# A change to a kernel

A Trainium2 kernel in Tile for eight cores. Each change is traced through the code before it is run; then its result is given, and at the end why.

## The inputs

From the reference program:

~~~python
kernel_name = 'mk_xattn_ffn_d1_seqx_r4_ae4b90'
~~~

The reference program's inputs, by name, type and shape, before any split over the cores:

~~~text
x: bfloat16 [4, 512, 512]
ctx_512: bfloat16 [4, 512, 128]
L0_xattn_W0: bfloat16 [8, 128, 64]
L0_xattn_a_self0: bfloat16 [8, 64]
L0_xattn_a_neigh0: bfloat16 [8, 64]
L0_xattn_b0: bfloat16 [8, 64]
L0_xattn_W1: bfloat16 [8, 512, 64]
L0_xattn_a_self1: bfloat16 [8, 64]
L0_xattn_a_neigh1: bfloat16 [8, 64]
L0_xattn_b1: bfloat16 [8, 64]
L0_ffn_W1: bfloat16 [2048, 512]
L0_ffn_W2: bfloat16 [512, 2048]
~~~

## The kernel

This version passes the check below.

~~~python
from contextlib import ExitStack
from concourse import bass, mybir, masks
from concourse.libnrt import PhysicalAddress
from concourse.replica_groups import get_hbm_peer, logical_to_physical_core_id
from concourse.kernels.custom_comms.operand import get_peer_info
F32 = mybir.dt.float32
BF16 = mybir.dt.bfloat16
FP16 = mybir.dt.float16
U16 = mybir.dt.uint16
ALU = mybir.AluOpType
ACTF = mybir.ActivationFunctionType
AX = mybir.AxisListType
Pool = mybir.EngineType.Pool
H, FO, N, DFF = 8, 64, 512, 2048
MASK_VAL = -1.0e10
def input_shard_spec():
    return {
        "x": (("core_a", "core_b"), "hbm", None),
        "ctx_512": (("core_a", "core_b"), None, None),
        "L0_ffn_W1": (("core_a", "core_b", "hbm"), None),
        "L0_ffn_W2": (None, ("core_a", "core_b", "hbm")),
    }
def _rank_pa(arm, r):
    base = arm.logical - arm.logical % 8
    phys = logical_to_physical_core_id(base + r, arm.node_id_4)
    return PhysicalAddress.from_phys(phys, node_id=arm.node_id_4)
def kernel(tc, ins, outs):
    nc = tc.nc
    out = outs[0]
    x, ctx = ins["x"], ins["ctx_512"]
    W0, W1 = ins["L0_xattn_W0"], ins["L0_xattn_W1"]
    E = mybir.EngineType
    with ExitStack() as es:
        es.enter_context(tc.manual_schedule(engines={E.PE, E.Activation, E.DVE, E.Pool}))
        cst = es.enter_context(tc.sbuf_pool(name="cst", bufs=1))
        wk = es.enter_context(tc.sbuf_pool(name="wk", bufs=2))
        ps = es.enter_context(tc.psum_pool(name="ps", bufs=2))
        def misc(shape, dt, name, tag="misc"):
            return ps.tile(shape, dt, name=name, tag=tag, bufs=2 if tag in ("pt", "misc") else 1)
        xr = cst.tile([128, 2, 512], BF16, name="xr")
        cx = cst.tile([128, 4, 128], BF16, name="cx")
        w0 = cst.tile([128, H, FO], BF16, name="w0")
        w1 = cst.tile([128, 4, H, FO], BF16, name="w1")
        avec = [cst.tile([8, 128], BF16, name=f"avec{l}") for l in range(2)]
        brow = [cst.tile([1, 512], BF16, name=f"brow{l}") for l in range(2)]
        f1s = cst.tile([128, 2, 512], BF16, name="f1s")
        f2s = cst.tile([128, 4, 256], BF16, name="f2s")
        def load_a(eng, l, i):
            k = ("a_self", "a_neigh")[i] + str(l)
            eng.dma_start(out=avec[l][4 * i : 4 * i + 4, :], in_=ins["L0_xattn_" + k].rearrange("(k h) o -> k (h o)", k=4))
        def load_b(eng, l):
            eng.dma_start(out=brow[l][:], in_=ins[f"L0_xattn_b{l}"].rearrange("h o -> (h o)").unsqueeze(0))
        nc.sync.dma_start(out=w0[:], in_=W0.rearrange("h f o -> f h o"))
        load_a(nc.scalar, 0, 0)
        nc.sync.dma_start(out=cx[:], in_=ctx[0].rearrange("(t p) d -> p t d", p=128))
        load_a(nc.scalar, 0, 1)
        nc.sync.dma_start(out=xr[:], in_=x[0].rearrange("(t p) d -> p t d", p=128))
        for kt in range(4):
            nc.sync.dma_start(
                out=w1[:, kt], in_=W1[:, kt * 128 : (kt + 1) * 128, :].rearrange("h f o -> f h o")
            )
        load_b(nc.sync, 0)
        load_a(nc.sync, 1, 0)
        load_a(nc.sync, 1, 1)
        nc.sync.dma_start(out=f1s[:], in_=ins["L0_ffn_W1"].rearrange("(t p) d -> p t d", p=128))
        nc.sync.dma_start(out=f2s[:], in_=ins["L0_ffn_W2"].rearrange("(t p) f -> p t f", p=128))
        load_b(nc.sync, 1)
        sp_pid = nc.sync.partition_id()
        identf = cst.tile([128, 128], F32, name="identf")
        masks.make_identity(nc, identf[:])
        wz = cst.tile([128, 512], BF16, name="wz")
        nc.vector.memset(wz[:], 0.0)
        half = nc.vector.partition_id() & 1
        def warm(n, tag="misc"):
            w = misc([128, 512], F32, "warm", tag)
            for _ in range(n):
                nc.tensor.matmul(w[:], lhsT=wz[:, 0:128], rhs=wz[:], start=True, stop=True)
        warm(8)
        identb = cst.tile([128, 128], BF16, name="identb")
        nc.vector.tensor_copy(out=identb[:], in_=identf[:])
        nidentb = cst.tile([128, 128], BF16, name="nidentb")
        nc.vector.tensor_scalar_mul(out=nidentb[:], in0=identf[:], scalar1=-1.0)
        idq = identf[:].rearrange("p (q r) -> p r q", q=4)
        rowm = cst.tile([128, 4], F32, name="rowm")
        nc.vector.tensor_reduce(out=rowm[:], in_=idq[:, 0:4, :], axis=AX.X, op=ALU.add)
        mcN = cst.tile([128, 2], F32, name="mcN")
        nc.vector.tensor_add(out=mcN[:, 0:1], in0=rowm[:, 1:2], in1=rowm[:, 3:4])
        nc.vector.tensor_add(out=mcN[:, 1:2], in0=rowm[:, 0:1], in1=rowm[:, 2:3])
        nrowm = cst.tile([128, 4], F32, name="nrowm")
        nc.vector.tensor_scalar_mul(out=nrowm[:], in0=rowm[:], scalar1=-1.0)
        hmask = cst.tile([128, 4, H], F32, name="hmask")
        nc.gpsimd.memset(hmask[:], 0.0)
        for kb in range(4):
            for lo in (0, 64):
                h = 2 * kb + lo // 64
                nc.gpsimd.memset(hmask[lo : lo + 64, kb, h : h + 1], 1.0)
        phalf = cst.tile([128, 1], F32, name="phalf")
        nc.gpsimd.memset(phalf[:], 0.5)
        mhalf = cst.tile([128, 2], F32, name="mhalf")
        nc.gpsimd.memset(mhalf[:], -0.5)
        was = []
        for l in range(2):
            wa_ = cst.tile([128, (1, 4)[l], 4, 32], BF16, name=f"wa{l}")
            nc.gpsimd.memset(wa_[:], 0.0)
            was.append(wa_)
        onesrow = cst.tile([1, 128], BF16, name="onesrow")
        nc.gpsimd.memset(onesrow[:], 1.0)
        feats_ = []
        for l in range(2):
            ft = cst.tile([128, 4, H, FO + 1], BF16, name=f"feat{l}")
            nc.gpsimd.memset(ft[:, :, :, FO : FO + 1], 1.0)
            feats_.append(ft)
        onesf = cst.tile([128, 128], F32, name="onesf")
        nc.gpsimd.memset(onesf[:], 1.0)
        mone = cst.tile([128, 1], F32, name="mone")
        nc.gpsimd.memset(mone[:], -1.0)
        nmagic = cst.tile([128, 1], F32, name="nmagic")
        nc.gpsimd.memset(nmagic[:], -192.0)
        magic = cst.tile([128, 1], F32, name="magic")
        nc.gpsimd.memset(magic[:], 1536.0)
        identh = cst.tile([128, 128], FP16, name="identh")
        nc.gpsimd.tensor_copy(out=identh[:], in_=identf[:])
        psum_my = cst.tile([128, 2], F32, name="psum_my")
        psum_all = cst.tile([128, 8, 2], F32, name="psum_all")
        q1my = cst.tile([128, 4 * 256], BF16, name="q1my")
        q2my = cst.tile([128, 2 * 512], BF16, name="q2my")
        q1 = cst.tile([128, 8, 4 * 256], BF16, name="q1")
        q2 = cst.tile([128, 8, 2 * 512], BF16, name="q2")
        hT = [cst.tile([128, 4, 128], BF16, name=f"hT{t}") for t in range(4)]
        obuf = [cst.tile([128, 512], BF16, name=f"obuf{t}") for t in range(2)]
        gbuf = [cst.tile([128, 8, 512], BF16, name=f"gbuf{t}") for t in range(2)]
        cc = es.enter_context(
            tc.collective(
                replica_groups=[list(range(8))],
                shared_outs=[psum_all[:], q1[:], q2[:], hT[2][:], hT[3][:], gbuf[0][:], gbuf[1][:]],
                sems=8,
            )
        )
        s_sum, s_q1, s_q2, s_h0, s_h1, s_g0, s_g1, s_g2 = cc.sems
        st = wk.tile([128, 2, 6], F32, name="st")
        mv = cst.tile([128, 2, 2], F32, name="mv")
        ve = cst.tile([128, 2], F32, name="ve")
        rs = cst.tile([128, 2], F32, name="rs")
        nB = cst.tile([128, 2, 512], F32, name="nB")
        adj = cst.tile([128, 2, 512], F32, name="adj")
        def ln_stats(t):
            nc.vector.bn_stats(out=st[:, t, :], in_=xr[:, t, :])
        def ln_rs():
            for t in range(2):
                nc.vector.bn_aggr(out=mv[:, t, :], in_=st[:, t, :])
            nc.vector.tensor_scalar_add(out=ve[:], in0=mv[:, :, 1], scalar1=1e-5)
            nc.gpsimd.tensor_tensor(out=rs[:], in0=ve[:], in1=mhalf[:], op=ALU.pow)
        def mask_term(t):
            for hf in range(2):
                src = (half * 256) if hf == 0 else (256 - half * 256)
                nc.vector.tensor_scalar(
                    out=adj[:, t, hf * 256 : hf * 256 + 256], in0=xr[:, t, bass.ds(src, 256)],
                    scalar1=mv[:, t, 0:1], scalar2=rs[:, t : t + 1], op0=ALU.subtract, op1=ALU.mult,
                )
            nc.vector.tensor_scalar(
                out=nB[:, t, :], in0=adj[:, t, :], scalar1=1.0, scalar2=MASK_VAL,
                op0=ALU.subtract, op1=ALU.mult,
            )
        def amat_t(l):
            pa_ = misc([128, 8], BF16, "pa_", "av")
            nc.tensor.transpose(pa_[:], avec[l][:], identb[0:8, 0:8])
            return pa_
        def amat(l, pa_):
            acol = cst.tile([128, 8], F32, name=f"acol{l}")
            nc.vector.tensor_copy(out=acol[:], in_=pa_[:])
            a = cst.tile([128, 4, 2, H], BF16, name=f"amat{l}")
            for sn in range(2):
                nc.vector.scalar_tensor_tensor(
                    out=a[:, :, sn, :], in0=acol[:, 4 * sn : 4 * sn + 4].unsqueeze(2).to_broadcast([128, 4, H]),
                    scalar=(-1.0, 1.0)[sn], in1=hmask[:], op0=ALU.mult, op1=ALU.mult,
                )
            return a
        def fold_t(wblks, tag):
            pw = misc([128, len(wblks), 4, 128], BF16, "pw", tag)
            for i, w in enumerate(wblks):
                for b in range(4):
                    nc.tensor.transpose(pw[:, i, b, :], w[:, b * 128 : (b + 1) * 128], identb[:])
            return pw
        def fold_e(pw, n):
            wT = wk.tile([128, n, 4, 128], BF16, name="wT", tag=f"wT{n}")
            nc.scalar.copy(out=wT[:], in_=pw[:])
            return wT
        def fold_m(wT, n, a, tag):
            pf = misc([128, n, 2, H], F32, "pf", tag)
            for k in range(n):
                for kb in range(4):
                    nc.tensor.matmul(
                        pf[:, k].rearrange("p s h -> p (s h)"), lhsT=wT[:, k, kb, :],
                        rhs=a[:, kb].rearrange("p s h -> p (s h)"), start=(kb == 0), stop=(kb == 3),
                    )
            return pf
        def fold_w(l, k0, n, pf):
            for k in range(n):
                nc.vector.tensor_copy(
                    out=was[l][:, k0 + k, :, 0:4].rearrange("p q (g s) -> p s g q", s=2),
                    in_=pf[:, k].rearrange("p s (g q) -> p s g q", g=2),
                )
        cxT = cst.tile([128, 4, 128], BF16, name="cxT")
        pa0 = amat_t(0)
        pw0 = fold_t([w0[:].rearrange("p h o -> p (h o)")], "pp")
        amat0 = amat(0, pa0)
        wT0 = fold_e(pw0, 1)
        pc = misc([128, 4, 128], BF16, "pc", "misc")
        for jt in range(4):
            nc.tensor.transpose(pc[:, jt, :], cx[:, jt, :], identb[:])
        nc.vector.tensor_copy(out=cxT[:, 0:2, :], in_=pc[:, bass.ds(half * 2, 2), :])
        nc.vector.tensor_copy(out=cxT[:, 2:4, :], in_=pc[:, bass.ds(2 - half * 2, 2), :])
        pf0 = fold_m(wT0, 1, amat0, "pp")
        fold_w(0, 0, 1, pf0)
        warm(2, "misc")
        class Gat:
            def __init__(self, l, rowsT, wts):
                self.l, self.rowsT, self.wts, self.wa = l, rowsT, wts, was[l]
                self.kn = len(wts)
                self.feat = feats_[l]
                self.avt = {}
                self.sl = cst.tile([128, 2, 2, 128], BF16, name=f"sl{l}")
                self.nrow = cst.tile([128, 4, 128], BF16, name=f"nrow{l}")
            def rows_m(self, t0, t1, tag="misc", p=None):
                p = misc([128, t1 - t0, 128], F32, "prw", tag) if p is None else p
                for t in range(t0, t1):
                    for k in range(self.kn):
                        nc.tensor.matmul(
                            p[:, t - t0, :], lhsT=self.wa[:, k].rearrange("p q r -> p (q r)"), rhs=self.rowsT(t, k),
                            start=(k == 0), stop=(k == self.kn - 1),
                        )
                return t0, t1, p
            def rows_e(self, t0, t1, p):
                self.rows_n(t0, t1, p)
                if t0 < 2:
                    self.rows_s(t0, min(t1, 2), p)
            def rows_n(self, t0, t1, p):
                nc.scalar.activation(
                    out=self.nrow[:, t0:t1, :], in_=p[:, :, :], func=ACTF.Identity, scale=mcN[:, 0:1], bias=mcN[:, 1:2]
                )
            def rows_s(self, t0, te, p, o=0):
                for g in range(2):
                    nc.vector.tensor_scalar(
                        out=self.sl[:, g, t0:te, :], in0=p[:, o : o + te - t0, :], scalar1=rowm[:, 2 * g : 2 * g + 1],
                        scalar2=nrowm[:, 2 * g + 1 : 2 * g + 2], op0=ALU.mult, op1=ALU.add,
                    )
            def feats_m(self, jt, tag="misc", p=None):
                p = misc([128, 512], F32, "pft", tag) if p is None else p
                for k in range(self.kn):
                    nc.tensor.matmul(p[:, :], lhsT=self.rowsT(jt, k), rhs=self.wts[k], start=(k == 0), stop=False)
                nc.tensor.matmul(p[:, :], lhsT=onesrow[:], rhs=brow[self.l][:], start=False, stop=True)
                return jt, p
            def feats_e(self, jt, p):
                nc.scalar.copy(out=self.feat[:, jt, :, 0:FO], in_=p[:, :].rearrange("p (h o) -> p h o", h=H))
            def tmm(self, s):
                it, hp = s // 4, s % 4
                pt = ps.tile([128, 2, 512], F32, name="pt", tag="pt")
                for hh in range(2):
                    h = 2 * hp + hh
                    g, q = h // 4, h % 4
                    nc.tensor.matmul(
                        pt[:, hh, :], lhsT=self.sl[32 * q : 32 * q + 32, g, it, :],
                        rhs=self.nrow[32 * q : 32 * q + 32].rearrange("k a b -> k (a b)"), start=True, stop=True,
                    )
                return pt
            def relu(self, pt):
                lk = wk.tile([128, 2, 512], BF16, name="lk", tag="lk")
                nc.scalar.activation(out=lk[:], in_=pt[:], func=ACTF.Relu, scale=0.8)
                return lk
            def acc(self, pt, lk):
                for hh in range(2):
                    nc.tensor.matmul(pt[:, hh, :], lhsT=nidentb[:], rhs=lk[:, hh, :], start=False, stop=True, skip_group_check=True)
            def ttr(self, s, pt):
                e = wk.tile([128, 2, 512], F32, name="e", tag="e", bufs=3)
                mn = wk.tile([128, 2], F32, name="mn", tag="mn", bufs=4)
                for hh in range(2):
                    nc.vector.tensor_tensor_reduce(
                        out=e[:, hh, :], in0=nB[:, s // 4, :], in1=pt[:, hh, :], scale=1.0, scalar=3.0e38,
                        op0=ALU.add, op1=ALU.min, accum_out=mn[:, hh : hh + 1],
                    )
                return e, mn
            def sub(self, e, mn):
                d = wk.tile([128, 2, 512], F32, name="d", tag="d")
                for hh in range(2):
                    nc.gpsimd.tensor_scalar(
                        out=d[:, hh, :], in0=e[:, hh, :], scalar1=-1.0, scalar2=mn[:, hh : hh + 1],
                        op0=ALU.mult, op1=ALU.add,
                    )
                return d
            def exp(self, d):
                p = wk.tile([128, 2, 4, 128], BF16, name="p", tag="p")
                pf = p[:].rearrange("p a b c -> p a (b c)")
                if isinstance(d, tuple):
                    e, mn = d
                    for hh in range(2):
                        nc.scalar.activation(out=pf[:, hh], in_=e[:, hh, :], func=ACTF.Exp, scale=-1.0, bias=mn[:, hh : hh + 1])
                else:
                    nc.scalar.activation(out=pf, in_=d[:], func=ACTF.Exp)
                return p
            def trans(self, p, tag="pp", heads=(0, 1)):
                pp = misc([128, 2, 4, 128], BF16, "pp", tag)
                self.trans_h(pp, p, heads)
                return pp
            def trans_h(self, pp, p, heads):
                for hh in heads:
                    for jb in range(4):
                        nc.tensor.transpose(pp[:, hh, jb, :], p[:, hh, jb, :], identb[:])
            def evac(self, pp, act):
                pT = wk.tile([128, 2, 4, 128], BF16, name="pT", tag="pT", bufs=3)
                if act is None:
                    return pT
                if act:
                    nc.scalar.copy(out=pT[:], in_=pp[:])
                else:
                    nc.vector.tensor_copy(out=pT[:], in_=pp[:])
                return pT
            def av(self, s, pT, tag="av", heads=(0, 1)):
                it, hp = s // 4, s % 4
                if hp % 2 == 0:
                    self.avt[it, hp // 2] = misc([128, 4, FO + 1], F32, "avt", tag)
                for hh in heads:
                    h = 2 * hp + hh
                    for jb in range(4):
                        nc.tensor.matmul(
                            self.avt[it, hp // 2][:, h % 4, :], lhsT=pT[:, hh, jb, :], rhs=self.feat[:, jb, h, :],
                            start=(jb == 0), stop=(jb == 3),
                        )
            def epiA(self, it, g):
                a = self.avt.pop((it, g))
                rc = wk.tile([128, 4], F32, name="rc", tag="rc")
                v = wk.tile([128, 4, FO], F32, name="v", tag="v")
                nc.vector.reciprocal(out=rc[:], in_=a[:, :, FO])
                nc.vector.tensor_mul(
                    out=v[:], in0=a[:, :, 0:FO], in1=rc[:].unsqueeze(2).to_broadcast([128, 4, FO])
                )
                m = wk.tile([128, 256], F32, name="m", tag="m")
                nc.vector.tensor_scalar_min(out=m[:], in0=v[:].rearrange("p h o -> p (h o)"), scalar1=0.0)
                return it, g, v, m
            def epiB(self, it, g, v, m):
                nc.scalar.activation(out=m[:], in_=m[:], func=ACTF.Exp)
            def epiC(self, it, g, v, m):
                ho = wk.tile([128, 256], BF16 if self.l == 0 else F32, name="ho", tag=f"ho{self.l}")
                nc.vector.scalar_tensor_tensor(
                    out=ho[:], in0=m[:], scalar=-1.0, in1=v[:].rearrange("p h o -> p (h o)"), op0=ALU.add, op1=ALU.max
                )
                return it, g, ho
            def run(self, done, hooks, act_evac=()):
                P = 8
                pt, lk, dd, pp, tp, pT = {}, {}, {}, {}, {}, {}
                ep, nxt = None, []
                def hook(s, place):
                    for f in hooks.get((s, place), ()):
                        f()
                pt[0] = self.tmm(0)
                pt[1] = self.tmm(1)
                for s in range(-1, P - 1):
                    late, prev = [], nxt
                    nxt = []
                    lk[s + 1] = self.relu(pt[s + 1])
                    hook(s, "r")
                    if s == P - 2:
                        self.epiB(*ep)
                    if 0 <= s - 1:
                        pp[s - 1] = self.exp(dd.pop(s - 1))
                    hook(s, 0)
                    if 0 <= s - 2:
                        pT[s - 2] = self.evac(tp.pop(s - 2), (s - 2) in act_evac)
                    if s == P - 2:
                        late, nxt = done(*self.epiC(*ep))
                        ep = None
                    self.acc(pt[s + 1], lk.pop(s + 1))
                    em = self.ttr(s + 1, pt.pop(s + 1))
                    dd[s + 1] = em if s + 1 == P - 1 else self.sub(*em)
                    if 2 <= s + 2 < P:
                        pt[s + 2] = self.tmm(s + 2)
                    if 0 <= s - 2:
                        self.av(s - 2, pT.pop(s - 2))
                    if ep:
                        self.epiB(*ep)
                        late, nxt = done(*self.epiC(*ep))
                        ep = None
                    hook(s, 1)
                    for f in prev:
                        f()
                    hook(s, 2)
                    if 0 <= s - 1:
                        tp[s - 1] = self.trans(pp.pop(s - 1))
                    if 0 <= s - 2 and (s - 2) % 2 == 1:
                        ep = self.epiA((s - 2) // 4, ((s - 2) % 4) // 2)
                    for f in late:
                        f()
                    hook(s, 3)
                assert ep is None
                p6 = self.exp(dd.pop(6))
                p7 = self.exp(dd.pop(7))
                t6 = self.trans(p6, "misc")
                hook("d", 0)
                pT5 = self.evac(tp.pop(5), False)
                for f in nxt:
                    f()
                self.av(5, pT5)
                hook("d", 1)
                t7 = self.trans(p7)
                pT6 = self.evac(t6, False)
                hook("d", 2)
                pT7 = self.evac(t7, None)
                nc.vector.tensor_copy(out=pT7[:, 0], in_=t7[:, 0])
                nc.scalar.copy(out=pT7[:, 1], in_=t7[:, 1])
                hook("d", 3)
                ep = self.epiA(1, 0)
                hook("d", 4)
                self.av(6, pT6, "misc")
                self.av(7, pT7)
                self.epiB(*ep)
                hook("d", 5)
                ep2 = self.epiA(1, 1)
                c = self.epiC(*ep)
                self.epiB(*ep2)
                late, nxt = done(*c)
                hook("d", 6)
                for f in late:
                    f()
                c = self.epiC(*ep2)
                late2, nxt2 = done(*c)
                for f in nxt + late2 + nxt2:
                    f()
        box = {}
        def put(key, f, *a):
            def g():
                box[key] = f(*a)
            return g
        def put2(key, f, *a):
            def g(x):
                box[key] = f(x, *a)
            return g
        def use(key, f):
            def g():
                r = box.pop(key)
                f(*r) if isinstance(r, tuple) else f(r)
            return g
        g0 = Gat(0, lambda jt, k: cxT[:, jt, :], [w0[:].rearrange("p h o -> p (h o)")])
        r0 = g0.rows_m(0, 4, "pt")[2]
        w1f = [w1[:, k].rearrange("p h o -> p (h o)") for k in range(4)]
        pw01 = fold_t(w1f[0:2], "misc")
        nc.scalar.activation(
            out=g0.nrow[:, 0:2, :], in_=r0[:, 0:2, :], func=ACTF.Identity, scale=mcN[:, 0:1], bias=mcN[:, 1:2]
        )
        g0.rows_s(0, 1, r0)
        nc.vector.tensor_scalar(
            out=g0.nrow[:, 2:4, :], in0=r0[:, 2:4, :], scalar1=mcN[:, 0:1], scalar2=mcN[:, 1:2], op0=ALU.mult, op1=ALU.add
        )
        ln_stats(0)
        ln_stats(1)
        ln_rs()
        g0.rows_s(1, 2, r0, 1)
        mask_term(0)
        wmean = cst.tile([128, 2], F32, name="wmean")
        wscale = cst.tile([128, 2], F32, name="wscale")
        fws = (f1s[:].rearrange("p t d -> p (t d)"), f2s[:].rearrange("p t d -> p (t d)"))
        qw = [cst.tile([128, 1024], BF16, name=f"qw{i}") for i in range(2)]
        absw = [cst.tile([128, 1024], BF16, name=f"absw{i}") for i in range(2)]
        def abs_v(i):
            nc.vector.tensor_scalar(
                out=absw[i][:].bitcast(U16), in0=fws[i].bitcast(U16), scalar1=0x7FFF, scalar2=None, op0=ALU.bitwise_and
            )
        def abs_m():
            p = misc([128, 2], F32, "pabs")
            for i in range(2):
                for b in range(8):
                    nc.tensor.matmul(p[:, i : i + 1], lhsT=absw[i][:, b * 128 : (b + 1) * 128], rhs=feats_[0][:, 0, 0, FO : FO + 1], start=(b == 0), stop=(b == 7))
            return p
        def abs_e(p):
            nc.vector.tensor_copy(out=psum_my[:], in_=p[:])
        def gather_sums():
            inc = cc.remote_dma_broadcast_einops(
                psum_all[:], psum_my[:], remote_sem=s_sum, repeat="R p c -> S p R c"
            )
            cc.wait_inc(s_sum, inc, acquire=[psum_all[:]])
        def means_m():
            pt_ = misc([128, 16], F32, "pt_")
            nc.tensor.matmul(pt_[:], lhsT=onesf[:], rhs=psum_all[:].rearrange("p r c -> p (r c)"), start=True, stop=True)
            return pt_
        def means_e(pt_):
            nc.vector.tensor_reduce(out=wmean[:], in_=pt_[:].rearrange("p (r c) -> p c r", c=2), axis=AX.X, op=ALU.add)
            nc.vector.tensor_scalar(out=wmean[:], in0=wmean[:], scalar1=1.0 / (DFF * 512), scalar2=1e-5, op0=ALU.mult, op1=ALU.max)
            nc.vector.reciprocal(out=wscale[:], in_=wmean[:])
        def scale_w(i):
            nc.gpsimd.tensor_scalar(out=qw[i][:], in0=fws[i], scalar1=wscale[:, i : i + 1], scalar2=192.0, op0=ALU.mult, op1=ALU.add)
        def quant_c(i):
            nc.vector.tensor_scalar(out=qw[i][:], in0=qw[i][:], scalar1=191.0, scalar2=193.0, op0=ALU.max, op1=ALU.min)
        def quant_t(i, tag):
            pq = misc([128, 8, 128], BF16, "pq", tag)
            for b in range(8):
                o = (b % 2) * 512 + (b // 2) * 128 if i == 0 else (b % 4) * 256 + (b // 4) * 128
                nc.tensor.transpose(pq[:, b, :], qw[i][:, o : o + 128], identb[:])
            return i, pq
        def quant_e(i, pq):
            pqf = pq[:].rearrange("p a b -> p (a b)")
            if i == 0:
                nc.scalar.activation(out=q1my[:], in_=pqf, func=ACTF.Identity, bias=nmagic[:])
            else:
                nc.vector.tensor_scalar_add(out=q2my[:], in0=pqf, scalar1=-192.0)
        def send_w(i):
            full, sem = ((q1, s_q1), (q2, s_q2))[i]
            inc = cc.remote_dma_broadcast_einops(full[:], (q1my, q2my)[i][:], remote_sem=sem, repeat="R p c -> S p R c")
            cc.wait_inc(sem, inc, acquire=[full[:]])
        def pair_send(dst, src, sem):
            for arm in tc.SwitchCoreId([Pool], n=128):
                p = get_hbm_peer(arm.pa)
                cc.remote_dma(dst, src, remote_sem=sem, pid=p.peer_pid, routing_id=p.peer_routing_id, dma_engine_mask=p.peer_dma_mask)
            cc.wait_inc(sem, 16, acquire=[dst])
        def done0(it, g, ho):
            def late():
                ph = misc([128, 2, 128], BF16, "ph")
                for k in range(2):
                    nc.tensor.transpose(ph[:, k, :], ho[:, k * 128 : (k + 1) * 128], identb[:])
                box["ph", g] = ph
            def nxt():
                nc.vector.tensor_copy(out=hT[it][:, 2 * g : 2 * g + 2, :], in_=box.pop(("ph", g))[:])
                if g == 1:
                    pair_send(hT[2 + it][:], hT[it][:], (s_h0, s_h1)[it])
            return [late], [nxt]
        g1 = Gat(1, lambda jt, k: hT[jt][:, k, :], w1f)
        def f0m(j, tag="misc"):
            return put(("f0", j), g0.feats_m, j, tag)
        def f0e(j):
            return use(("f0", j), g0.feats_e)
        def drain0():
            X = ps.tile([128, 2, 512], F32, name="X", tag="pt")
            box["r02"] = [g1.rows_m(t, t + 1, p=X[:, 1, t * 128 : t * 128 + 128].unsqueeze(1)) for t in (0, 2)]
            box["fx"] = g1.feats_m(0, p=X[:, 0, :])
        def drain0_e():
            r0, r2 = box["r02"]
            g1.rows_n(*r0)
            g1.rows_n(*r2)
            g1.feats_e(*box.pop("fx"))
        amat1 = []
        f0m(0)()
        g0.run(
            done0,
            {
                (-1, "r"): [f0m(1, "av"), lambda: warm(1, "misc")],
                (-1, 1): [f0e(0), lambda: amat1.append(amat(1, amat_t(1)))],
                (0, "r"): [f0e(1), lambda: box.__setitem__("wT01", fold_e(pw01, 2))],
                (0, 1): [f0m(2), lambda: mask_term(1)],
                (0, 3): [f0m(3, "av")],
                (1, "r"): [f0e(2)],
                (1, 1): [f0e(3), use("wT01", lambda w: put("p01", fold_m, w, 2, amat1[0], "misc")())],
                (1, 3): [use("p01", lambda pf: fold_w(1, 0, 2, pf)), put("w23", fold_t, w1f[2:4], "misc")],
                (2, 1): [use("w23", put2("wT23", fold_e, 2)), lambda: abs_v(0), lambda: abs_v(1)],
                (2, 3): [use("wT23", lambda w: put("p23", fold_m, w, 2, amat1[0], "misc")()), put("abs", abs_m)],
                (3, 1): [use("p23", lambda pf: fold_w(1, 2, 2, pf)), use("abs", abs_e), gather_sums],
                (6, 1): [put("mean", means_m)],
                ("d", 0): [lambda: warm(2, "pt"), use("mean", means_e), lambda: scale_w(0), lambda: scale_w(1)],
                ("d", 4): [lambda: drain0()],
                ("d", 5): [lambda: warm(1, "av"), put("f2", g1.feats_m, 2, "pt")],
                ("d", 6): [lambda: drain0_e()],
            },
        )
        r1 = g1.rows_m(1, 2, "pp")
        g1.rows_s(0, 1, box.pop("r02")[0][2])
        g1.rows_n(*r1)
        use("f2", g1.feats_e)()
        warm(2, "misc")
        r3 = g1.rows_m(3, 4, "av")
        g1.rows_n(*r3)
        g1.rows_s(1, 2, r1[2])
        quant_c(0)
        quant_c(1)
        x1 = cst.tile([128, 2, 512], F32, name="x1")
        fs = [dict() for _ in range(2)]
        for it in range(2):
            for nm, w in (("st", 12), ("mx", 4), ("mv", 2), ("nm", 1), ("ve", 1), ("rs", 1), ("t2", 5),
                          ("tm", 1), ("sc", 1), ("bi", 1), ("dq", 1), ("ham", 8), ("hm", 1), ("sc2", 1), ("dq2", 1)):
                fs[it][nm] = cst.tile([128, w], F32, name=f"f{nm}{it}")
            fs[it]["xq"] = cst.tile([128, 512], FP16, name=f"xq{it}")
            fs[it]["xqT"] = cst.tile([128, 4, 128], BF16, name=f"xqT{it}")
            fs[it]["hs"] = cst.tile([128, DFF], F32, name=f"hs{it}")
            fs[it]["hq"] = cst.tile([128, DFF], FP16, name=f"hq{it}")
            fs[it]["hqT"] = cst.tile([128, 16, 128], BF16, name=f"hqT{it}")
        def done1(it, g, ho):
            f, o = fs[it], g * 256
            nc.vector.tensor_tensor_reduce(
                out=x1[:, it, o : o + 256], in0=xr[:, it, o : o + 256], in1=ho[:], scale=1.0, scalar=-3.0e38,
                op0=ALU.add, op1=ALU.max, accum_out=f["mx"][:, g : g + 1],
            )
            x_stats(it, g)
            if (it, g) != (1, 1):
                x_min(it, g)
            return [], []
        def x_stats(it, g):
            nc.vector.bn_stats(out=fs[it]["st"][:, 6 * g : 6 * g + 6], in_=x1[:, it, g * 256 : g * 256 + 256])
        def x_min(it, g):
            nc.vector.tensor_reduce(out=fs[it]["mx"][:, 2 + g : 3 + g], in_=x1[:, it, g * 256 : g * 256 + 256], axis=AX.X, op=ALU.min)
        CL = 1e-5 / 127.0
        def pre_a(it):
            f = fs[it]
            nc.vector.bn_aggr(out=f["mv"][:], in_=f["st"][:].rearrange("p (c s) -> p c s", s=6))
            nc.vector.tensor_scalar(out=f["ve"][:], in0=f["mv"][:, 1:2], scalar1=1e-5, scalar2=CL * CL, op0=ALU.add, op1=ALU.mult)
            nc.gpsimd.tensor_tensor(out=f["t2"][:, 4:5], in0=f["ve"][:], in1=phalf[:], op=ALU.pow)
        def pre_a2(it):
            f = fs[it]
            if it:
                x_min(it, 1)
            nc.vector.tensor_scalar(
                out=f["t2"][:, 0:4], in0=f["mx"][:], scalar1=f["mv"][:, 0:1], scalar2=1.0 / 127.0, op0=ALU.subtract, op1=ALU.mult
            )
            nc.vector.tensor_scalar_mul(out=f["nm"][:], in0=f["mv"][:, 0:1], scalar1=-1.0)
        def pre_b(it):
            f = fs[it]
            nc.vector.tensor_reduce(out=f["tm"][:], in_=f["t2"][:], axis=AX.X, op=ALU.max, apply_absolute_value=True)
        def pre_b2(it):
            f = fs[it]
            nc.vector.reciprocal(out=f["sc"][:], in_=f["tm"][:])
            nc.vector.tensor_scalar(out=f["bi"][:], in0=f["sc"][:], scalar1=f["nm"][:], scalar2=1536.0, op0=ALU.mult, op1=ALU.add)
        def pre_x(it):
            f = fs[it]
            if it:
                nc.vector.tensor_scalar(out=f["xq"][:], in0=x1[:, it, :], scalar1=f["sc"][:], scalar2=f["bi"][:], op0=ALU.mult, op1=ALU.add)
            else:
                nc.scalar.activation(out=f["xq"][:], in_=x1[:, it, :], func=ACTF.Identity, scale=f["sc"][:], bias=f["bi"][:])
        def pre_d(it):
            f = fs[it]
            e = nc.gpsimd
            e.tensor_tensor(out=f["rs"][:], in0=f["t2"][:, 4:5], in1=mone[:], op=ALU.pow)
            e.tensor_scalar(out=f["dq"][:], in0=f["tm"][:], scalar1=f["rs"][:], scalar2=wmean[:, 0:1], op0=ALU.mult, op1=ALU.mult)
            e.tensor_scalar(out=f["dq"][:], in0=f["dq"][:], scalar1=CL, scalar2=None, op0=ALU.mult)
        def pre_t(it):
            px = misc([128, 4, 128], FP16, "px")
            for k in range(4):
                nc.tensor.transpose(px[:, k, :], fs[it]["xq"][:, k * 128 : (k + 1) * 128], identh[:])
            return it, px
        def pre_e(it, px):
            nc.vector.tensor_scalar(out=fs[it]["xqT"][:], in0=px[:], scalar1=1536.0, scalar2=127.0, op0=ALU.subtract, op1=ALU.min)
        q1v = q1[:].rearrange("p r (k f) -> p r k f", k=4)
        def silu_table():
            t = wk.tile([128, 1], F32, name="tbl")
            nc.scalar.activation(out=t[:], in_=mone[:], func=ACTF.Silu)
        def up(it, c):
            f = fs[it]
            if it:
                p = misc([128, 512], F32, "pu", ("misc", "misc", "pp", "av")[c])
            else:
                if c % 2 == 0:
                    f["pm"] = ps.tile([128, 2, 512], F32, name="pm", tag="pt")
                p = f["pm"][:, c % 2, :]
            f["pm", c] = p
            for k in range(4):
                nc.tensor.matmul(p[:, :], lhsT=f["xqT"][:, k, :], rhs=q1v[:, 2 * c : 2 * c + 2, k, :], start=(k == 0), stop=(k == 3))
        def silu(it, c):
            f = fs[it]
            nc.scalar.activation(out=f["hs"][:, c * 512 : (c + 1) * 512], in_=f["pm", c][:, :], func=ACTF.Silu, scale=f["dq"][:])
        def absmax(it, c):
            f = fs[it]
            nc.vector.tensor_reduce(out=f["ham"][:, c : c + 1], in_=f["hs"][:, c * 512 : (c + 1) * 512], axis=AX.X, op=ALU.max, apply_absolute_value=True)
        def chain_a(it):
            f = fs[it]
            nc.vector.tensor_reduce(out=f["ham"][:, 4:5], in_=f["ham"][:, 0:3], axis=AX.X, op=ALU.max)
            nc.vector.tensor_scalar_max(out=f["ham"][:, 4:5], in0=f["ham"][:, 4:5], scalar1=1e-5)
        def chain_b(it):
            f = fs[it]
            nc.vector.tensor_scalar(out=f["hm"][:], in0=f["ham"][:, 3:4], scalar1=f["ham"][:, 4:5], scalar2=1.0 / 127.0, op0=ALU.max, op1=ALU.mult)
            nc.vector.reciprocal(out=f["sc2"][:], in_=f["hm"][:])
        def requant(it, c, act):
            f = fs[it]
            o = slice(c * 512, (c + 1) * 512)
            if act:
                nc.scalar.activation(out=f["hq"][:, o], in_=f["hs"][:, o], func=ACTF.Identity, scale=f["sc2"][:], bias=magic[:])
            else:
                nc.vector.tensor_scalar(out=f["hq"][:, o], in0=f["hs"][:, o], scalar1=f["sc2"][:], scalar2=1536.0, op0=ALU.mult, op1=ALU.add)
        def down_t(it, c):
            f = fs[it]
            pg = misc([128, 4, 128], FP16, "pg", ("misc", "misc", "pp", "misc")[c])
            for b in range(4):
                nc.tensor.transpose(pg[:, b, :], f["hq"][:, (c * 4 + b) * 128 : (c * 4 + b + 1) * 128], identh[:])
            f["pg", c] = pg
        def down_e(it, c):
            f = fs[it]
            nc.vector.tensor_scalar(out=f["hqT"][:, c * 4 : c * 4 + 4, :], in0=f.pop(("pg", c))[:], scalar1=1536.0, scalar2=127.0, op0=ALU.subtract, op1=ALU.min)
        def down(it, c):
            f = fs[it]
            if c == 0:
                f["po"] = misc([128, 512], F32, "po", "pt")
            for lo, hi in ((0, 512),) if c < 3 or it == 0 else ((0, 256), (256, 512)):
                for b in range(4):
                    kk = c * 4 + b
                    nc.tensor.matmul(
                        f["po"][:, lo:hi], lhsT=f["hqT"][:, kk, :], rhs=q2[:, kk // 2, (kk % 2) * 512 + lo : (kk % 2) * 512 + hi],
                        start=(kk == 0), stop=(kk == 15), skip_group_check=True,
                    )
        def finish_d(it):
            f = fs[it]
            nc.vector.tensor_scalar(out=f["dq2"][:], in0=f["hm"][:], scalar1=wmean[:, 1:2], scalar2=None, op0=ALU.mult)
        def finish(it, lo, hi, sem):
            f = fs[it]
            nc.vector.scalar_tensor_tensor(out=obuf[it][:, lo:hi], in0=f["po"][:, lo:hi], scalar=f["dq2"][:], in1=x1[:, it, lo:hi], op0=ALU.mult, op1=ALU.add)
            dst = gbuf[it][:, :, lo:hi]
            for arm in tc.SwitchCoreId([Pool], n=256):
                r = arm.logical % 8
                if r == 0:
                    tot = sum(get_peer_info(_rank_pa(arm, k), arm.pa).peer_dma_mask.bit_count() for k in range(1, 8))
                    cc.wait_inc(sem, tot, acquire=[dst])
                else:
                    p = get_peer_info(arm.pa, _rank_pa(arm, 0))
                    cc.remote_dma(dst[:, r, :], obuf[it][:, lo:hi], remote_sem=sem, pid=p.peer_pid, routing_id=p.peer_routing_id, dma_engine_mask=p.peer_dma_mask)
            of = out.rearrange("b (u t p) d -> t p (b u) d", t=2, p=128)[it]
            with tc.If(sp_pid == 0):
                nc.sync.dma_start(out=of[:, 0, lo:hi], in_=obuf[it][:, lo:hi])
                nc.sync.dma_start(out=of[:, 1:8, lo:hi], in_=dst[:, 1:8, :])
        g1.run(
            done1,
            {
                (-1, "r"): [put("f1", g1.feats_m, 1)],
                (-1, 1): [lambda: warm(1, "av")],
                (0, "r"): [use("f1", g1.feats_e)],
                (0, 1): [put("f3", g1.feats_m, 3)],
                (1, "r"): [use("f3", g1.feats_e)],
                (2, 3): [put("q0", quant_t, 0, "misc")],
                (3, 0): [use("q0", quant_e), lambda: send_w(0)],
                (3, 3): [put("q1", quant_t, 1, "misc")],
                (4, 0): [use("q1", quant_e), lambda: send_w(1)],
                ("d", 0): [lambda: pre_a(0)],
                ("d", 1): [lambda: pre_a2(0)],
                ("d", 2): [lambda: pre_b(0)],
                ("d", 3): [lambda: pre_b2(0), lambda: pre_x(0), lambda: pre_d(0)],
                ("d", 5): [put("x0", pre_t, 0)],
                ("d", 6): [use("x0", pre_e), lambda: silu_table(), lambda: up(0, 0), lambda: up(0, 1), lambda: up(0, 2), lambda: up(0, 3)],
            },
            act_evac=(1,),
        )
        pre_a(1)
        silu(0, 0)
        silu(0, 1)
        pre_a2(1)
        pre_b(1)
        pre_b2(1)
        pre_x(1)
        pre_d(1)
        pre_e(*pre_t(1))
        absmax(0, 0)
        silu(0, 2)
        silu(0, 3)
        absmax(0, 1)
        for c in range(4):
            up(1, c)
        absmax(0, 2)
        chain_a(0)
        silu(1, 0)
        silu(1, 1)
        absmax(0, 3)
        chain_b(0)
        requant(0, 0, False)
        requant(0, 1, True)
        down_t(0, 0)
        down_t(0, 1)
        requant(0, 2, False)
        requant(0, 3, True)
        down_e(0, 0)
        down_e(0, 1)
        down_t(0, 2)
        down_t(0, 3)
        silu(1, 2)
        down(0, 0)
        down(0, 1)
        down_e(0, 2)
        absmax(1, 0)
        down_e(0, 3)
        silu(1, 3)
        absmax(1, 1)
        down(0, 2)
        down(0, 3)
        absmax(1, 2)
        chain_a(1)
        absmax(1, 3)
        chain_b(1)
        finish_d(0)
        requant(1, 0, False)
        requant(1, 1, True)
        down_t(1, 0)
        down_e(1, 0)
        requant(1, 2, False)
        down_t(1, 1)
        requant(1, 3, True)
        down_e(1, 1)
        down(1, 0)
        down_t(1, 2)
        down_e(1, 2)
        finish(0, 0, 512, s_g0)
        down(1, 1)
        down_t(1, 3)
        down_e(1, 3)
        finish_d(1)
        down(1, 2)
        down(1, 3)
        finish(1, 0, 256, s_g1)
        finish(1, 256, 512, s_g2)
~~~

## The check

Each version is built for the chip and then run in the instruction-level simulator with its race detector on. The run must end, and the outputs must be finite and agree with the reference within bounds. A version can fail by a data race, a semaphore race, a deadlock, NaN or inf, wrong values, a read of memory that it has not written, or a refusal by the build. The simulator fills memory that was never written with NaN and refuses most reads of bytes that still belong to an earlier tile. Tile gives a tile its slot at its first write; tiles of one tag take their slots in the order in which the code first writes them, while other ready work may be reordered; a deadlock over slots is found when the kernel is built.

## Change 1, to the kernel above

~~~diff
--- before.py
+++ after.py
@@ -219,7 +219,7 @@
                 self.kn = len(wts)
                 self.feat = feats_[l]
                 self.avt = {}
-                self.sl = cst.tile([128, 2, 2, 128], BF16, name=f"sl{l}")
+                self.sl = [cst.tile([128, 2, 128], BF16, name=f"sl{l}{g}") for g in range(2)]
                 self.nrow = cst.tile([128, 4, 128], BF16, name=f"nrow{l}")
             def rows_m(self, t0, t1, tag="misc", p=None):
                 p = misc([128, t1 - t0, 128], F32, "prw", tag) if p is None else p
@@ -238,10 +238,10 @@
                 nc.scalar.activation(
                     out=self.nrow[:, t0:t1, :], in_=p[:, :, :], func=ACTF.Identity, scale=mcN[:, 0:1], bias=mcN[:, 1:2]
                 )
-            def rows_s(self, t0, te, p, o=0):
-                for g in range(2):
+            def rows_s(self, t0, te, p, o=0, groups=(0, 1)):
+                for g in groups:
                     nc.vector.tensor_scalar(
-                        out=self.sl[:, g, t0:te, :], in0=p[:, o : o + te - t0, :], scalar1=rowm[:, 2 * g : 2 * g + 1],
+                        out=self.sl[g][:, t0:te, :], in0=p[:, o : o + te - t0, :], scalar1=rowm[:, 2 * g : 2 * g + 1],
                         scalar2=nrowm[:, 2 * g + 1 : 2 * g + 2], op0=ALU.mult, op1=ALU.add,
                     )
             def feats_m(self, jt, tag="misc", p=None):
@@ -259,7 +259,7 @@
                     h = 2 * hp + hh
                     g, q = h // 4, h % 4
                     nc.tensor.matmul(
-                        pt[:, hh, :], lhsT=self.sl[32 * q : 32 * q + 32, g, it, :],
+                        pt[:, hh, :], lhsT=self.sl[g][32 * q : 32 * q + 32, it, :],
                         rhs=self.nrow[32 * q : 32 * q + 32].rearrange("k a b -> k (a b)"), start=True, stop=True,
                     )
                 return pt
@@ -414,13 +414,17 @@
                 self.epiB(*ep)
                 hook("d", 5)
                 ep2 = self.epiA(1, 1)
+                self.epiB(*ep2)
+                hook("d", "e")
                 c = self.epiC(*ep)
-                self.epiB(*ep2)
+                hook("d", 6)
+                if self.l:
+                    c2 = self.epiC(*ep2)
                 late, nxt = done(*c)
-                hook("d", 6)
+                hook("d", 7)
                 for f in late:
                     f()
-                c = self.epiC(*ep2)
+                c = c2 if self.l else self.epiC(*ep2)
                 late2, nxt2 = done(*c)
                 for f in nxt + late2 + nxt2:
                     f()
@@ -439,20 +443,16 @@
                 f(*r) if isinstance(r, tuple) else f(r)
             return g
         g0 = Gat(0, lambda jt, k: cxT[:, jt, :], [w0[:].rearrange("p h o -> p (h o)")])
-        r0 = g0.rows_m(0, 4, "pt")[2]
+        rb = g0.rows_m(0, 2, "av")[2]
+        r0 = g0.rows_m(0, 4, "pp")
         w1f = [w1[:, k].rearrange("p h o -> p (h o)") for k in range(4)]
+        ln_stats(0)
+        g0.rows_s(0, 2, rb, groups=(0,))
+        g0.rows_n(*r0)
         pw01 = fold_t(w1f[0:2], "misc")
-        nc.scalar.activation(
-            out=g0.nrow[:, 0:2, :], in_=r0[:, 0:2, :], func=ACTF.Identity, scale=mcN[:, 0:1], bias=mcN[:, 1:2]
-        )
-        g0.rows_s(0, 1, r0)
-        nc.vector.tensor_scalar(
-            out=g0.nrow[:, 2:4, :], in0=r0[:, 2:4, :], scalar1=mcN[:, 0:1], scalar2=mcN[:, 1:2], op0=ALU.mult, op1=ALU.add
-        )
-        ln_stats(0)
         ln_stats(1)
         ln_rs()
-        g0.rows_s(1, 2, r0, 1)
+        g0.rows_s(0, 2, rb, groups=(1,))
         mask_term(0)
         wmean = cst.tile([128, 2], F32, name="wmean")
         wscale = cst.tile([128, 2], F32, name="wscale")
@@ -536,13 +536,14 @@
             g1.feats_e(*box.pop("fx"))
         amat1 = []
         f0m(0)()
+        warm(2, "pt")
         g0.run(
             done0,
             {
-                (-1, "r"): [f0m(1, "av"), lambda: warm(1, "misc")],
-                (-1, 1): [f0e(0), lambda: amat1.append(amat(1, amat_t(1)))],
-                (0, "r"): [f0e(1), lambda: box.__setitem__("wT01", fold_e(pw01, 2))],
-                (0, 1): [f0m(2), lambda: mask_term(1)],
+                (-1, "r"): [f0m(1, "av"), lambda: warm(2, "pp")],
+                (-1, 1): [f0e(0), lambda: warm(1, "pp")],
+                (0, "r"): [lambda: warm(1, "pp"), f0e(1), lambda: box.__setitem__("wT01", fold_e(pw01, 2))],
+                (0, 1): [f0m(2), lambda: mask_term(1), lambda: amat1.append(amat(1, amat_t(1)))],
                 (0, 3): [f0m(3, "av")],
                 (1, "r"): [f0e(2)],
                 (1, 1): [f0e(3), use("wT01", lambda w: put("p01", fold_m, w, 2, amat1[0], "misc")())],
@@ -550,11 +551,12 @@
                 (2, 1): [use("w23", put2("wT23", fold_e, 2)), lambda: abs_v(0), lambda: abs_v(1)],
                 (2, 3): [use("wT23", lambda w: put("p23", fold_m, w, 2, amat1[0], "misc")()), put("abs", abs_m)],
                 (3, 1): [use("p23", lambda pf: fold_w(1, 2, 2, pf)), use("abs", abs_e), gather_sums],
+                **{(k, "r"): [lambda: warm(1, "misc")] for k in range(4, 7)},
                 (6, 1): [put("mean", means_m)],
                 ("d", 0): [lambda: warm(2, "pt"), use("mean", means_e), lambda: scale_w(0), lambda: scale_w(1)],
                 ("d", 4): [lambda: drain0()],
                 ("d", 5): [lambda: warm(1, "av"), put("f2", g1.feats_m, 2, "pt")],
-                ("d", 6): [lambda: drain0_e()],
+                ("d", 7): [lambda: drain0_e()],
             },
         )
         r1 = g1.rows_m(1, 2, "pp")
@@ -584,9 +586,12 @@
                 out=x1[:, it, o : o + 256], in0=xr[:, it, o : o + 256], in1=ho[:], scale=1.0, scalar=-3.0e38,
                 op0=ALU.add, op1=ALU.max, accum_out=f["mx"][:, g : g + 1],
             )
-            x_stats(it, g)
-            if (it, g) != (1, 1):
+            if it == 0:
+                x_stats(it, g)
                 x_min(it, g)
+            elif g == 1:
+                x_stats(1, 0)
+                x_stats(1, 1)
             return [], []
         def x_stats(it, g):
             nc.vector.bn_stats(out=fs[it]["st"][:, 6 * g : 6 * g + 6], in_=x1[:, it, g * 256 : g * 256 + 256])
@@ -601,6 +606,7 @@
         def pre_a2(it):
             f = fs[it]
             if it:
+                x_min(it, 0)
                 x_min(it, 1)
             nc.vector.tensor_scalar(
                 out=f["t2"][:, 0:4], in0=f["mx"][:], scalar1=f["mv"][:, 0:1], scalar2=1.0 / 127.0, op0=ALU.subtract, op1=ALU.mult
@@ -714,17 +720,19 @@
                 (-1, 1): [lambda: warm(1, "av")],
                 (0, "r"): [use("f1", g1.feats_e)],
                 (0, 1): [put("f3", g1.feats_m, 3)],
-                (1, "r"): [use("f3", g1.feats_e)],
                 (2, 3): [put("q0", quant_t, 0, "misc")],
                 (3, 0): [use("q0", quant_e), lambda: send_w(0)],
                 (3, 3): [put("q1", quant_t, 1, "misc")],
                 (4, 0): [use("q1", quant_e), lambda: send_w(1)],
-                ("d", 0): [lambda: pre_a(0)],
+                **{(k, "r"): [lambda: warm(1, "misc")] for k in range(2, 7)},
+                (1, "r"): [use("f3", g1.feats_e)],
+                ("d", 0): [lambda: warm(2, "pt"), lambda: pre_a(0)],
                 ("d", 1): [lambda: pre_a2(0)],
                 ("d", 2): [lambda: pre_b(0)],
                 ("d", 3): [lambda: pre_b2(0), lambda: pre_x(0), lambda: pre_d(0)],
                 ("d", 5): [put("x0", pre_t, 0)],
-                ("d", 6): [use("x0", pre_e), lambda: silu_table(), lambda: up(0, 0), lambda: up(0, 1), lambda: up(0, 2), lambda: up(0, 3)],
+                ("d", "e"): [lambda: warm(2, "av"), lambda: silu_table(), use("x0", pre_e)],
+                ("d", 6): [ lambda: up(0, 0), lambda: up(0, 1), lambda: up(0, 2), lambda: up(0, 3)],
             },
             act_evac=(1,),
         )
@@ -736,37 +744,40 @@
         pre_b2(1)
         pre_x(1)
         pre_d(1)
-        pre_e(*pre_t(1))
         absmax(0, 0)
+        px1 = pre_t(1)
         silu(0, 2)
         silu(0, 3)
+        pre_e(*px1)
         absmax(0, 1)
-        for c in range(4):
-            up(1, c)
         absmax(0, 2)
         chain_a(0)
-        silu(1, 0)
-        silu(1, 1)
         absmax(0, 3)
         chain_b(0)
+        up(1, 0)
+        up(1, 1)
+        up(1, 2)
+        silu(1, 0)
         requant(0, 0, False)
         requant(0, 1, True)
+        silu(1, 1)
         down_t(0, 0)
+        requant(0, 2, False)
+        down_e(0, 0)
+        up(1, 3)
+        requant(0, 3, True)
         down_t(0, 1)
-        requant(0, 2, False)
-        requant(0, 3, True)
-        down_e(0, 0)
+        silu(1, 2)
         down_e(0, 1)
+        down(0, 0)
         down_t(0, 2)
+        absmax(1, 0)
+        silu(1, 3)
+        down_e(0, 2)
+        down(0, 1)
         down_t(0, 3)
-        silu(1, 2)
-        down(0, 0)
-        down(0, 1)
-        down_e(0, 2)
-        absmax(1, 0)
+        absmax(1, 1)
         down_e(0, 3)
-        silu(1, 3)
-        absmax(1, 1)
         down(0, 2)
         down(0, 3)
         absmax(1, 2)
@@ -774,22 +785,22 @@
         absmax(1, 3)
         chain_b(1)
         finish_d(0)
+        finish_d(1)
         requant(1, 0, False)
         requant(1, 1, True)
         down_t(1, 0)
+        requant(1, 2, False)
         down_e(1, 0)
-        requant(1, 2, False)
         down_t(1, 1)
         requant(1, 3, True)
         down_e(1, 1)
         down(1, 0)
         down_t(1, 2)
+        finish(0, 0, 512, s_g0)
         down_e(1, 2)
-        finish(0, 0, 512, s_g0)
         down(1, 1)
         down_t(1, 3)
         down_e(1, 3)
-        finish_d(1)
         down(1, 2)
         down(1, 3)
         finish(1, 0, 256, s_g1)
~~~

### Trace

1. Hunks in order.
 - `sl` becomes two tiles per layer, one per `g`. `rows_s` gains `groups`. `tmm` reads `self.sl[g]`.
 - In the `run` drain, `epiB(*ep2)` moves before `epiC(*ep)`, hooks `"e"` and 7 are added, and layer 1 computes `c2` early.
 - The layer-0 prologue uses `rb` (tag av) and `r0` (tag pp) in place of one pt tile, and `nrow` comes from one ScalarE call.
 - Warm matmuls are added in tags pt, pp, misc and av. `amat_t(1)` moves to (0, 1), and `drain0_e` to hook 7.
 - `done1`, `pre_a2`: stats and minimum for `it == 1` are delayed.
 - Layer-1 hooks: `silu_table` and `pre_e(0)` move to `"e"`.
 - The feed-forward tail is reordered. `finish_d(1)` and `finish(0, ...)` move earlier.

2. `sl` shapes. Each tile is [128, 2, 128] bf16, 512 bytes per partition, so two equal the old 1024. The names are sl00, sl01, sl10 and sl11, all distinct. `self.sl[g][32*q : 32*q+32, it, :]` is [32, 128] and keeps the start partition of `nrow[32*q:...]`. Does any old indexing remain? `rows_s` and `tmm` are the only users, and both are changed.

3. Who writes `sl` for layer 0? `rows_s(0, 2, rb, groups=(0,))` writes `sl[0][:, 0:2]` from `p[:, 0:2, :]`, and the call with `groups=(1,)` writes `sl[1][:, 0:2]`. Both stand before `run`. `tmm(0)` has it=0, hp=0, so heads 0 and 1 and g=0. `tmm(2)` has g=1; `tmm(7)` has it=1, g=1. All are written. Layer 1 writes [0:1] and [1:2] for both groups through the default.

4. Prologue PSUM. `rb` is 2×128 fp32, 1 KiB, in av. `r0[2]` is 4×128 fp32, 2 KiB, in pp. The av predecessor is `pa0`, read by the `acol` copy in `amat(0, pa0)`, earlier. The pp predecessor is `pf0`, read by `fold_w(0, 0, 1, pf0)`, earlier. `r0` is the tuple (0, 4, p), so `rows_n(*r0)` fits, and it writes all of `nrow[:, 0:4, :]` with the same scale and bias as the two removed instructions. VectorE reads the av bank and ScalarE the pp bank; these are different banks, so the Trainium skill's PSUM page, by which two engines collide on one bank and quadrant, raises nothing here.

5. Can a prologue tile block the start of `run`? `f0m(1, "av")` needs `rb` free; its last read is the group-1 `rows_s`, issued before `run` and waiting only on the PE work that produced `rb` and on VectorE predecessors. `ln_rs` uses Pool's `rs`, which needs `ve`, issued before it. `mask_term(0)` follows. `warm(2, "pp")` needs `rows_n(*r0)`, already issued on ScalarE. `warm(2, "pt")` has no reader, so `tmm(0)` and `tmm(1)` obtain the two pt slots. No cycle.

6. First trips of layer 0. At (-1, 1) and (0, "r") pp warms follow one another with no reader. The first real pp tile is `trans` at s=1. At (0, 1), `amat_t(1)` takes av: its holder `f0(1)` is read by `f0e(1)` at (0, "r"). `f0m(3, "av")` at (0, 3) waits for the `acol` copy, issued at (0, 1). `f0e(3)` at (1, 1) frees av before `av(0)` at s=2. `amat1[0]` is first used at (1, 1), after (0, 1). For misc, `pw01` is read at (0, "r") and `f0(0)` at (-1, 1), so `f0m(2)` finds a slot.

7. Could the misc warms at s=4..6 fill both slots? At (3, 1) `p23` and `abs` are read. At s=4 the warm has no reader; the late `ph` takes a slot and is copied in s=5 through `prev`. At (5, "r") the warm uses the other slot and frees it. At s=6 there come the warm, then `means_m`, then `ph`. Next `t6` needs one of the last two. `means_e` is issued later in code but on VectorE, and depends only on `means_m`, ahead of `t6` on PE, and on earlier VectorE work. It therefore frees the slot while PE waits; this closes by engine dependencies.

8. Layer-0 drain. `m`, `v`, `rc` have two slots from pool `wk`, so `ep` and `ep2` both fit; earlier ones were consumed by their `epiC`. `epiB(ep2)` needs only `epiA(1, 1)`, which reads the misc `avt` from `av(7)`. `drain0_e` at 7 reads `box["r02"]` and `box["fx"]`, both set at 4. X and `f2` fill the two pt slots until then; nothing on PE asks for pt between. Late then transposes `ph` 0, `nxt` copies it, `late2` and `nxt2` follow: only two misc tiles at most.

9. Layer 1, misc trips. (1, "r") reads `f3`; the dict keys 2..6 do not overwrite it. `q0` is written at (2, 3) and read at (3, 0), so the warm at (3, "r") uses the other slot. `q1` behaves alike at s=4. Drain: `t6` misc, evacuated to `pT6`; `avt(1,1)` misc; `px` takes the slot of `t6`.

10. Layer-1 drain at `"e"`. `warm(2, "av")` needs `avt(1,0)` read by `epiA(1, 0)`, issued after hook 3. `pre_e` reads `px` from hook 5 and writes `xqT`, which `up(0, ...)` reads at 6. `silu_table` follows both Exp calls. The four `up(0, c)` use two pt tiles; the d0 warm there has no reader. `ho1` has two slots: `c` and `c2` fit, since the earlier `ho` tiles were consumed by `done1`.

11. Stats for it=1. Is any `st` or `mx` column unwritten? `done1` at g=1 runs `x_stats(1, 0)` and `x_stats(1, 1)` after both x1 halves exist. `pre_a(1)` follows. `mx[:, 2]` and `mx[:, 3]` come from `x_min(1, 0)` and `x_min(1, 1)` in `pre_a2(1)`, before `t2` reads `mx[:]`. Closed by that order.

12. Tail tags. `px1` takes misc and is read before `up(1, 0)`. `up(1, 0)`, `up(1, 1)` fill misc, `up(1, 2)` pp. `down_t(0, 0)` waits for `silu(1, 0)`, and `down_t(0, 1)` for `silu(1, 1)`, each issued earlier on ScalarE with producers earlier on PE. `up(1, 3)` takes av, free after the warm. `down_t(0, 2)` in pp follows `silu(1, 2)`. `down_t(0, 3)` in misc uses the slot freed by `down_e(0, 0)`. `po` for it=0 takes a pt slot freed by the four `silu(0, c)`; for it=1 the other.

13. Tail data. `requant(0, c)` follows `chain_b(0)`, after all four `absmax(0, c)`. `chain_a(0)` reads columns 0:3, after absmax 0, 1, 2. `down(0, c)` each follows `down_e(0, c)`. `finish_d(1)` reads `hm` after `chain_b(1)`. `finish(0, 0, 512, s_g0)` follows `down(0, 3)`, with the same semaphore, destination and Pool order among finishes; moving it before `down_e(1, 2)` only delays VectorE until `po`, whose matmuls are earlier on PE.

14. Weighing. No step leaves a missing writer, a slot cycle or a changed semaphore count. The riskiest new access is `t6` asking for misc beside the added warms and the pending `means_m`; it closes because `means_e` waits only on work ahead of `t6`. The forecast is a pass.

Verdict before the run: it passes the check (chance of passing: 88 in 100).

### Result

The version passed the check.

## Why change 1 passed

A near version deadlocked:

~~~text
concourse.bass_interp.DeadlockException: Deadlock detected!
Tile warm_472 (needed by I-473, InstMatmult from kernel.py::77) is waiting for a slot of tag 'misc' of pool 'ps' (bufs=2); all of that tag's slots are held by pabs_453, pf_444.
If the tiles on a line above must be live at the same time, raise bufs= for their tag or give some of them another tag.
Core 0, ins I-478, InstMatmult from kernel.py::272 deadlocked waiting for instruction I-473, InstMatmult from kernel.py::77 to start in instruction I-478
Core 0, ins I-479, InstMatmult from kernel.py::272 deadlocked waiting for instruction I-478, InstMatmult from kernel.py::272 to start in instruction I-479
[cut]
~~~

From that version to this one:

~~~diff
--- before.py
+++ after.py
@@ -552,5 +552,5 @@
                 (2, 3): [use("wT23", lambda w: put("p23", fold_m, w, 2, amat1[0], "misc")()), put("abs", abs_m)],
                 (3, 1): [use("p23", lambda pf: fold_w(1, 2, 2, pf)), use("abs", abs_e), gather_sums],
-                **{(k, "r"): [lambda: warm(1, "misc")] for k in range(3, 7)},
+                **{(k, "r"): [lambda: warm(1, "misc")] for k in range(4, 7)},
                 (6, 1): [put("mean", means_m)],
                 ("d", 0): [lambda: warm(2, "pt"), use("mean", means_e), lambda: scale_w(0), lambda: scale_w(1)],
~~~

The tight place is the first added `warm(1, "misc")` of layer 0. Tag misc has two slots. Hook (2, 3) fills both: `put("p23", fold_m, ...)` makes a `pf` and `put("abs", abs_m)` a `pabs`. Their readers, `fold_w(1, 2, 2, pf)` and `abs_e`, stand at (3, 1) on VectorE.

In pass s=3 of `run` the order is `hook(s, "r")`, then `self.acc(pt[s + 1], ...)`, then `self.ttr(s + 1, ...)`, then `hook(s, 1)`. The near version's `range(3, 7)` puts a warm at (3, "r"). It waits for a slot held by `pabs_453, pf_444`. The acc matmuls follow it on PE: I-478 and I-479 come from kernel.py::272, the matmul line of `acc`, and the message shows I-478 waiting for I-473 and I-479 for I-478. `ttr(4)` needs that acc, and the three copies that free the slots, two in `fold_w` and one in `abs_e`, follow `ttr(4)` on VectorE. The circle closes.

With `range(4, 7)` the first warm comes at (4, "r"). By then PE has already issued acc(4), so `ttr(4)`, `fold_w` and `abs_e` need nothing behind the warm.

The message shows the deciding rule: a tile waits until a slot of its tag is released, and the PE instructions written after it wait too. For VectorE the written order is read from the code, where `E.DVE` stands in the same `manual_schedule` set as `E.PE`. The near version's deadlock was found while building, so nothing reached a chip.

The trace in hindsight. The forecast was right. Step 7 decided it: "At (3, 1) `p23` and `abs` are read", before the first warm at (4, "r"). It left out why those reads can run, namely that `ttr(4)` ahead of them on VectorE needs only acc(4), which PE issues before that warm. Step 14 ranked `t6` as riskiest; the near version shows that the tighter place was the start of the warm range.

Step 8 is false in "X and `f2` fill the two pt slots until then": both stay held past hook 7, X until `rows_s(0, 1, box.pop("r02")[0][2])` and `f2` until `use("f2", g1.feats_e)()`, both after `g0.run`.

The pass settles the slot doubts of steps 5 to 12 for the build.

To carry over. When filler matmuls in a shared PSUM tag are added to a pipelined loop, check at each trip that at least one slot of the tag is free, or that its holder's readers can run, without any instruction queued behind the filler on its engine.
